# A change to a kernel

A Trainium2 kernel in raw Bass for eight cores. Each change is traced through the code before it is run; then its result is given, and at the end why.

## The inputs

From the reference program:

~~~python
kernel_name = 'mk_perceiver_d1_seqx_r2_5f099f'
~~~

The reference program's inputs, by name, type and shape, before any split over the cores:

~~~text
x: float32 [32, 64, 512]
ctx_512: float32 [32, 512, 256]
L0_xattn_Wq: float32 [512, 512]
L0_xattn_bq: float32 [512]
L0_xattn_Wk: float32 [256, 512]
L0_xattn_bk: float32 [512]
L0_xattn_Wv: float32 [256, 512]
L0_xattn_bv: float32 [512]
L0_attn_Wq: float32 [512, 512]
L0_attn_bq: float32 [512]
L0_attn_gq: float32 [512]
L0_attn_betaq: float32 [512]
L0_attn_Wk: float32 [512, 512]
L0_attn_bk: float32 [512]
L0_attn_gk: float32 [512]
L0_attn_betak: float32 [512]
L0_attn_Wv: float32 [512, 512]
L0_attn_bv: float32 [512]
L0_attn_gv: float32 [512]
L0_attn_betav: float32 [512]
L0_attn_Wfq: float32 [512, 512]
L0_attn_bfq: float32 [512]
L0_attn_Wfk: float32 [512, 512]
L0_attn_bfk: float32 [512]
L0_attn_ga: float32 [512]
L0_attn_ba: float32 [512]
L0_attn_W1: float32 [512, 2048]
L0_attn_b1: float32 [2048]
L0_attn_W2: float32 [2048, 512]
L0_attn_b2: float32 [512]
L0_ffn_gate_w: float32 [512, 8]
L0_ffn_experts: float32 [8, 512, 512]
~~~

## The kernel

This version passes the check below. Parts that the changes do not touch are left out, as marked.

~~~python
import concourse.bass as bass
from concourse import mybir
from contextlib import ExitStack
CORES = 8
B, NQ, D = 32, 64, 512
BC = B // CORES
NK, KD = 512, 256
H, DH = 16, 32
MLP = 2048
E, SLOTS = 8, 8
P = 128
TOK = BC * NQ
T = TOK // P
BPT = P // NQ
DC, CC, KC = D // P, KD // P, NK // P
HC = P // DH
KVW = P + HC
ROWB = BC * HC
LN_EPS, GATE_MIN, DEN_EPS = 1e-5, 1e-6, 1e-6
SINKHORN_ROUNDS = 8
BS = BPT * SLOTS
# ... lines 22 to 43 left out
PIECES = WHOLE // PARTED
# ... lines 45 to 49 left out
for _name, _width in [("ident", P), ("block_mask", KVW), ("off_batch", TOK), ("head_of_row", H), ("row_to_feature", P),
                      ("row_is_bc", BC * DC), ("same_batch", P), ("slot_code", P), ("token_id", 1), ("probe_mask", HC),
# ... lines 52 to 54 left out
CONST_WIDTH = _at
# ... lines 56 to 88 left out
def build(nc, d, out):
# ... lines 90 to 98 left out
    with ctx:
        def sb(name, shape, dt=fp32):
            return ctx.enter_context(nc.sbuf_tensor(name, shape, dt))
        def sem(name):
            return ctx.enter_context(nc.semaphore(name))
        cst = sb("cst", [P, CONST_WIDTH])
        c = {n: cst[:, a:b] for n, (a, b) in CONST_COLS.items()}
        rows = sb("rows", [P, len(ROWS), D])
# ... lines 107 to 111 left out
        res = sb("res", [P, T, D])
# ... lines 113 to 124 left out
        oT = sb("oT", [P, 2, CC, TOK], f32r)
# ... lines 126 to 130 left out
        area = sb("area", [P, 2 * BC * NK * CC])
        HALF = BC * NK * CC
        ctxs = area[:, 0:HALF].rearrange("p (b k c) -> p b k c", b=BC, k=KC)
        ctxT = area[:, HALF:2 * HALF].rearrange("p (c b k) -> p c b k", c=CC, b=BC)
        W = T * D
        at = [0]
        def place(width):
            at[0] += width
            return area[:, at[0] - width:at[0]]
        qn = place(W).rearrange("p (t f) -> p t f", t=T)
        pqT = qn.rearrange("p t f -> p (t f)").rearrange("p (c q) -> p c q", c=DC)
        kv = place(BC * DC * KVW)
        kn = kv[:, 0:W].rearrange("p (t f) -> p t f", t=T)
        kv = kv.rearrange("p (b c w) -> p b c w", b=BC, c=DC)
# ... lines 145 to 148 left out
        kept = area[:, 0:KEPT * D].rearrange("p (n f) -> p n f", n=KEPT)
        held = area[:, KEPT * D:KEPT * D + PARTED * UNIT].rearrange("p (j k f) -> p j k f", j=PARTED, k=2)
        tail_at = KEPT * D + PARTED * UNIT
        wonT = area[:, tail_at:tail_at + 2 * T * P].rearrange("p (g t r) -> p g t r", g=2, t=T)
        routedT = area[:, tail_at + 2 * T * P:tail_at + 2 * T * P + DC * T * ROUTED].rearrange("p (k r) -> p k r", k=DC)
# ... lines 154 to 156 left out
        on = place(W).rearrange("p (t f) -> p t f", t=T)
# ... lines 158 to 161 left out
        s0kv = place(BC * DC * HC).rearrange("p (b c h) -> p b c h", b=BC, c=DC)
        aT = sb("aT", [P, CC * TOK])
        o32 = aT[:, :].rearrange("p (t c) -> p t c", t=T)
        aT = aT[:, :].rearrange("p (c q) -> p c q", c=CC)
# ... lines 166 to 170 left out
        probe = sb("probe", [P, DC, BC])
# ... lines 172 to 176 left out
        s0in = sb("s0in", [P, T, BPT * DC])
# ... lines 178 to 180 left out
        RB = BPT * DH
        by_row = c["ident"][0:RB, 0:RB].rearrange("p (b r) -> p r b", b=BPT)[:, 0:R, :]
# ... lines 183 to 191 left out
        spare_T = pT[:, :, :, :].rearrange("p t k q -> p (t k q)")
        routed = (spare_T[:, 0:D], spare_T[:, D:D + WIDTH])
        def native(u):
            return (g32.rearrange("p s f q -> p (s f q)"), spare, spare_T)[U_W1.index(u)]
        def half(u, w):
            if u in BORROWED:
                return (qT, kT)[u - U_EXP][:, w].rearrange("p c q -> p (c q)")
            return ring[:, slot_of(u), w, :]
        gate_of = sb("gate_of", [P, R])
        NORMS = ["x", "x1", "q", "k", "v", "o", "y"]
        bn_all = sb("bn_all", [P, len(NORMS), T, 9])
        bn = {n: bn_all[:, i] for i, n in enumerate(NORMS)}
        mv = {n: sb("mv_" + n, [P, T, 2]) for n in NORMS}
        rstd = {n: sb("rstd_" + n, [P, T]) for n in NORMS}
        banks = ctx.enter_context(nc.psum_tensor("banks", [P, 8, 512], fp32))
        col_inv = banks[:, 1, 2 * R:3 * R]
        row_sum = banks[:, 1, 3 * R:3 * R + T]
        XT_BANKS = {"x": (2, 3), "x1": (2, 3), "o": (6, 4), "y": (6, 7)}
        XT_NTH = {"x": 0, "x1": 1, "o": 2, "y": 3}
        GATE_BANK = 0
        RAW_BANK = 1
        S0_BANKS = (5, 1)
        s0_of = [banks[:, b, 2:3] for b in S0_BANKS]
        XQ_BANKS, XK_BANKS = (0, 1, 6, 7), slice(2, 4)
        Q_BANKS, K_BANKS, V_BANKS = (0, 4), (1, 5), (6, 2)
        QT_BANKS, KT_BANKS = (7, 3), (0, 4)
        LOGIT_BANKS, FK_BANKS = QT_BANKS, K_BANKS
        FQ_BANKS = (5, 4)
        KV_PAIRS = ((0, 6), (2, 4))
        ND_PAIRS = (0, 2)
        ON_BANKS = (7, 5)
        H1_BANKS = (0, 1, 7, 5)
        EXPERT_BANKS = (4, 5, 6, 7)
        GATHER_BANKS, ROUTED_BANKS, WON_BANK = (0, 2), (3, 0), 1
        SCATTERS = [(0, 0, PIECES), (1, 0, PIECES // 2), (1, PIECES // 2, PIECES)]
        def piece(n):
            return slice(n * WIDTH, (n + 1) * WIDTH)
        def scattered(t, a, b):
            return banks[:, t * PIECES + a:t * PIECES + b, 0:WIDTH]
        def bank(k):
            return banks[:, k, :]
        def two_banks(k):
            return banks[:, k:k + 2, 0:2 * KVW].rearrange("p a (k w) -> p a k w", k=2)
        def split(ap, n):
            return ap.rearrange("p (a b) -> p a b", a=n)
        def bc(ap, n, shape):
            return ap.unsqueeze(n).broadcast_to(shape)
        def chunks(ap):
            return split(ap, 2)
        def logits_of(t):
            b = bank(LOGIT_BANKS[t])
            return b[:, 0:P], b[:, P:P + 1]
        def scores_of(t):
            b = bank(LOGIT_BANKS[t])
            return b[:, 2 * P:2 * P + H], b[:, 3 * P:3 * P + BPT * DC]
        def q_bank(f):
            return bank(XQ_BANKS[f])[:, 0:TOK]
        def tile_cols(t):
            return slice(t * P, (t + 1) * P)
# ... lines 251 to 257 stand in the diff
        lo_dve, lo_pool = sem("lo_dve"), sem("lo_pool")
        unit_mm = sem("unit_mm")
        tile0_mm = sem("tile0_mm")
        mv_ready = {n: sem("mv_ready_" + n) for n in NORMS}
        rstd_ready = {n: sem("rstd_ready_" + n) for n in NORMS}
        norm_ready = {n: sem("norm_ready_" + n) for n in NORMS}
        dve_chain, pool_chain = sem("dve_chain"), sem("pool_chain")
        zeroed, idle_ready = sem("zeroed"), sem("idle_ready")
        bias_high, bias_ready, vec_high, vec_pairs = (sem(n) for n in ("bias_high", "bias_ready", "vec_high", "vec_pairs"))
        quads_ready = sem("quads_ready")
        gs_mm, raw_mm, raw_ready, mean_ready = (sem(n) for n in ("gs_mm", "raw_mm", "raw_ready", "mean_ready"))
        xn_added, res_ready = [sem(f"xn_added{t}") for t in range(T)], sem("res_ready")
        xT_mm, xT_hi, xT_lo = sem("xT_mm"), sem("xT_hi"), sem("xT_lo")
        qT_hi, qT_lo = sem("qT_hi"), sem("qT_lo")
        aT_ready, s0_mm, s0_ready = sem("aT_ready"), sem("s0_mm"), sem("s0_ready")
        sc_mm, abias_ready, probs_ready, rl_ready = (sem(n) for n in ("sc_mm", "abias_ready", "probs_ready", "rl_ready"))
        pT_mm, pT_ready, pv_mm, o_ready = (sem(n) for n in ("pT_mm", "pT_ready", "pv_mm", "o_ready"))
        oT_mm, oT_hi, oT_lo = sem("oT_mm"), sem("oT_hi"), sem("oT_lo")
        x1_ready, x2_ready = sem("x1_ready"), sem("x2_ready")
        QT_mm, QT_hi, QT_lo = sem("QT_mm"), sem("QT_hi"), sem("QT_lo")
        KT_mm, KT_hi, KT_lo = sem("KT_mm"), sem("KT_hi"), sem("KT_lo")
        ones_set, zero_done = sem("ones_set"), sem("zero_done")
        tanh_0, tanh_q, pq_ready = sem("tanh_0"), sem("tanh_q"), sem("pq_ready")
        tanh_k, pk_ready = sem("tanh_k"), sem("pk_ready")
        pm_ready, lg_mm, lm_ready, exp_ready = sem("pm_ready"), sem("lg_mm"), sem("lm_ready"), sem("exp_ready")
        score_ready, ex_mm, a32_ready = sem("score_ready"), sem("ex_mm"), sem("a32_ready")
        kv_mm, kv_block, kv_ready, nd_mm = sem("kv_mm"), sem("kv_block"), sem("kv_ready"), sem("nd_mm")
        g_raw, g_ready = sem("g_raw"), sem("g_ready")
        gl_mm, gates_ready = sem("gl_mm"), sem("gates_ready")
        cs_mm, sink_done, gates_mm, picks_ready, picks_mm = (
            sem(n) for n in ("cs_mm", "sink_done", "gates_mm", "picks_ready", "picks_mm"))
        kept_ready, added, x3_ready, out_done = (sem(n) for n in ("kept_ready", "added", "x3_ready", "out_done"))
        in_gathered = [sem(f"in_gathered{i}") for i in range(2)]
        won_zeroed, chosen_ready, won_ready, won_mm, wonT_ready = (
            sem(n) for n in ("won_zeroed", "chosen_ready", "won_ready", "won_mm", "wonT_ready"))
        gather_mm, routedT_ready, routed_mm, routed_ready, scatter_mm = (
            sem(n) for n in ("gather_mm", "routedT_ready", "routed_mm", "routed_ready", "scatter_mm"))
        def wait_low(eng, u):
            on_pool = u in POOL_UNITS
            eng.wait_ge(lo_pool if on_pool else lo_dve, len([v for v in split_upto(u) if (v in POOL_UNITS) == on_pool]))
        def wait_high(eng, u):
            if u == U_XQ:
                eng.wait_ge(first_high, 1)
            else:
                eng.wait_ge(hi_split, len(split_upto(u)) - 1)
        def wait_unit(eng, u):
            if u in NATIVE:
                eng.wait_ge(in_native, 16 * (U_W1.index(u) + 1))
            else:
                eng.wait_ge(in_unit[in_stage(u)], 16 * (SPLIT.index(u) // STAGES + 1))
        NTH = {"x_v": 1, "q": 2, "k": 3, "v": 4, "fk": 5, "w2": 6, "experts": 7}
        LAST_UNIT = {"x_v": U_XV, "q": U_Q + 1, "k": U_K + 1, "v": U_V + 1, "fk": U_FK + 1, "w2": U_EXP - 1}
        def wait_tile(eng, n, t):
            if t == 0:
                eng.wait_ge(tile0_mm, NTH[n])
            else:
                eng.wait_ge(unit_mm, finished(LAST_UNIT[n]))
        def whole(i, j):
            if i == 0:
                return rows[:, 2 * j:2 * j + 2, :] if j < WHOLE else held[:, j - WHOLE]
            return split(stage[:, second_half(j), :], 2)
        def wait_expert(eng, e, t):
            if t == 0:
                eng.wait_ge(tile0_mm, NTH["experts"] + e)
            else:
                eng.wait_ge(unit_mm, U_EXP + 2 * (e + 1))
        def low(eng, u):
            wait_high(eng, u)
            return eng.tensor_tensor(half(u, 1), stage[:, in_stage(u), :], half(u, 0).bitcast(fp32), ALU.subtract)
        block = ctx.enter_context(nc.Block())
        @block.sync
        def _(sp):
            def unit(u):
                if u in NATIVE:
                    if u == U_W1[0]:
                        sp.wait_ge(pT_mm, T)
                        sp.wait_ge(pv_mm, T)
                    sp.dma_start(native(u), d["weights"][u]).then_inc(in_native, 16)
                else:
                    n = SPLIT.index(u)
                    if n >= STAGES:
# ... lines 339 to 352 stand in the diff
                sp.dma_start(area[:, part], d["ctx"][:, part]).then_inc(in_ctx[t], 16)
                if t == 0:
                    sp.dma_start(cst[:, P:CONST_WIDTH], d["consts"][:, P:CONST_WIDTH]).then_inc(in_const, 16)
                    sp.wait_ge(xT_mm, T)
                    for q in range(QUADS):
                        sp.dma_start(bias_raw[q * DH:q * DH + 2, :], d["bias"][q]).then_inc(in_bias, 16)
            for u in range(4, 8):
                unit(u)
            sp.dma_start(rows[:, :, :], d["rows"].partition_broadcast(P)).then_inc(in_rows, 16)
            for u in LOADED[8:]:
                unit(u)
            for t in range(T):
                sp.wait_ge(norm_ready["o"], t + 1)
            for j in range(GATHERED):
                sp.dma_start(whole(0, j), d["weights"][U_GATHERED + j].rearrange("p (k f) -> p k f", k=2))\
                    .then_inc(in_gathered[0], 16)
            for j in range(GATHERED):
                wait_low(sp, SPLIT[len(SPLIT) + j - STAGES])
                sp.dma_start(whole(1, j), d["weights"][U_GATHERED + GATHERED + j].rearrange("p (k f) -> p k f", k=2))\
                    .then_inc(in_gathered[1], 16)
            for n, (t, a, b) in enumerate(SCATTERS):
                part = slice(a * WIDTH, b * WIDTH)
                sp.wait_ge(x3_ready, n + 1)
                sp.dma_start(out[t][:, part], res[:, t, part]).then_inc(out_done, 16)
            sp.wait_ge(out_done, 16 * len(SCATTERS))
        @block.gpsimd
        def _(pool):
            count = [0]
            def edge(ins):
                ins.then_inc(pool_chain, 1)
                count[0] += 1
                return count[0]
            def rsqrt(n, t):
                pool.wait_ge(mv_ready[n], t + 1)
                pool.tensor_tensor(rstd[n][:, t:t + 1], mv[n][:, t, 1:2], minus_half[:, :], ALU.pow)\
                    .then_inc(rstd_ready[n], 1)
            done = [0]
            def lows(upto):
                for u in split_upto(upto)[done[0]:]:
                    if u in POOL_UNITS:
                        low(pool, u).then_inc(lo_pool, 1)
                done[0] = len(split_upto(upto))
            def quads():
                pool.wait_ge(in_const, 16)
                for q in range(QUADS):
                    pool.tensor_scalar(quad_of[:, q, :], c["ones"], c["block_mask"][:, P + q:P + q + 1], None, ALU.mult)\
                        .then_inc(quads_ready, 1)
            def add_norm(t):
                pool.wait_ge(norm_ready["x1"], t + 1)
                pool.tensor_tensor(res[:, t, :], res[:, t, :], xn[:, t, :], ALU.add).then_inc(xn_added[t], 1)
            v = edge(pool.memset(minus_half[:, :], -0.5))
            pool.memset(pm[:, :, :, :], 0.0).then_inc(zeroed, 1)
            pool.wait_ge(pool_chain, v)
            for t in range(T):
                rsqrt("x", t)
            lows(0)
            pool.wait_ge(vec_high, 1)
            pool.tensor_tensor(bk_pair[:, :, 1], col["x_bk"], bk_pair[:, :, 0].bitcast(fp32), ALU.subtract).then_inc(vec_pairs, 1)
            lows(3)
            quads()
            lows(4)
            rsqrt("x1", 0)
            lows(6)
            rsqrt("x1", 1)
            pool.wait_ge(pv_mm, T)
            pool.memset(sv[:, :, :, P:KVW], 1.0).then_inc(ones_set, 1)
            def residual(t):
                pool.wait_ge(norm_ready["o"], t + 1)
                pool.wait_ge(xn_added[t], 1)
                pool.tensor_tensor(res[:, t, :], res[:, t, :], on[:, t, :], ALU.add).then_inc(res_ready, 1)
            rsqrt("q", 0)
            lows(8)
            rsqrt("k", 0)
            lows(9)
            rsqrt("q", 1)
            lows(12)
            rsqrt("k", 1)
            lows(10)
            rsqrt("v", 0)
            lows(11)
            rsqrt("v", 1)
            add_norm(1)
            lows(U_W1[3])
            lows(U_W1[3] + 1)
            rsqrt("o", 0)
            lows(U_W1[3] + 3)
            rsqrt("o", 1)
            residual(0)
            residual(1)
            pool.wait_ge(unit_mm, finished(U_W1[EARLY - 1]))
            pool.memset(won, 0.0).then_inc(won_zeroed, 1)
            lows(U_EXP - 1)
            for t in range(T):
# ... lines 446 to 453 stand in the diff
                for u in upto[done[0]:]:
                    wait_unit(act, u)
                    if freed_by(u) >= 0:
                        act.wait_ge(unit_mm, finished(freed_by(u)))
                    act.copy(half(u, 0), stage[:, in_stage(u), :]).then_inc(hi_split, 1)
                done[0] = max(done[0], len(upto))
            def high_halves(dst, t, bk, mm, nth, ready):
                act.wait_ge(mm, nth)
                for i in range(2):
                    act.copy(dst[:, 0, 2 * i:2 * i + 2, tile_cols(t)], split(bank(bk), DC)[:, 2 * i:2 * i + 2, :])\
                        .then_inc(ready, 1)
            def norm_high(n, t):
                high_halves(xT, t, XT_BANKS[n][t], xT_mm, XT_NTH[n] * T + t + 1, xT_hi)
            norm_high("x", 0)
            norm_high("x", 1)
            highs(1)
            act.wait_ge(in_cols, 16)
            act.copy(bk_pair[:, :, 0], col["x_bk"]).then_inc(vec_high, 1)
            highs(2)
            for u in range(2):
                act.wait_ge(unit_mm, U_XQ + u + 1)
                for o in range(2):
                    f = 2 * u + o
                    act.activation(qT[:, 0, f, :], q_bank(f), ACT.Identity,
                                   bias=col["x_bq"][:, f:f + 1]).then_inc(qT_hi, 1)
            act.activation(phi0[:, :], col["bfk"], ACT.Tanh).then_inc(tanh_0, 1)
            act.wait_ge(unit_mm, U_XK + 1)
            act.copy(aT, banks[:, XK_BANKS, 0:TOK]).then_inc(aT_ready, 1)
            def cross_probs(t):
                act.wait_ge(abias_ready, t + 1)
                act.activation(probs[:, t, :], bank(6 + t), ACT.Exp, bias=abias[:, t:t + 1],
                               accum_out=lsum[:, t:t + 1]).then_inc(probs_ready, 1)
            def probs_copy(t):
                act.wait_ge(pT_mm, t + 1)
                act.copy(pT[:, t], split(bank(2 + t), KC)).then_inc(pT_ready, 1)
            def attended_copy(t):
                act.wait_ge(pv_mm, t + 1)
                act.wait_ge(rl_ready, t + 1)
                act.activation(o32[:, t, :], bank(t)[:, 0:KD], ACT.Copy, scale=rl[:, t:t + 1]).then_inc(o_ready, 1)
            def attended_high(t):
                act.wait_ge(oT_mm, t + 1)
                act.copy(oT[:, 0, :, tile_cols(t)], split(bank(2 + t)[:, 0:CC * P], CC)).then_inc(oT_hi, 1)
            highs(3)
            cross_probs(0)
            probs_copy(0)
            cross_probs(1)
            act.wait_ge(in_const, 16)
            act.wait_ge(in_bias, 16 * QUADS)
            for i in range(2):
                act.activation(bias[:, i * D:(i + 1) * D], bias_raw[:, i * D:(i + 1) * D], ACT.Copy, scale=c["bias_sign"])\
                    .then_inc(bias_high, 1)
            attended_copy(0)
            probs_copy(1)
            attended_high(0)
            highs(5)
            attended_copy(1)
# ... lines 510 to 516 stand in the diff
                high_halves(qT, t, QT_BANKS[t], QT_mm, t + 1, QT_hi)
            def keys_high(t):
                high_halves(kT, t, KT_BANKS[t], KT_mm, t + 1, KT_hi)
            def probe_exp(t):
                act.wait_ge(lm_ready, t + 1)
                lw, s0_exp = logits_of(t)
                act.activation(lw, lw, ACT.Exp, bias=lneg[:, t, 1:2], accum_out=lsm[:, t, 0:1])
                act.activation(s0_exp, lneg[:, t, 1:2], ACT.Exp).then_inc(exp_ready, 1)
            def key_features(t):
                wait_tile(act, "fk", t)
                act.activation(pk[:, t, :], bank(FK_BANKS[t]), ACT.Tanh).then_inc(tanh_k, 1)
            def query_features(u):
                act.wait_ge(unit_mm, finished(U_FQ + u))
                halves = chunks(bank(FQ_BANKS[u]))
                for o in range(2):
                    f = 2 * u + o
                    ins = act.activation(halves[:, o, :], halves[:, o, :], ACT.Tanh, bias=col["bfq"][:, f:f + 1])
                ins.then_inc(tanh_q, 1)
                act.wait_ge(tanh_q, u + 1)
                act.activation(pqT[:, 2 * u:2 * u + 2, :], halves, ACT.Identity, bias=1.0).then_inc(pq_ready, 1)
            def second_blocks(t):
                act.wait_ge(kv_mm, t + 1)
                for h in range(HC):
                    act.activation(kv[:, t * BPT + 1, :, h * DH:(h + 1) * DH].rearrange("p (a k) w -> p a k w", a=2),
                                   two_banks(KV_PAIRS[t][1])[:, :, :, h * DH:(h + 1) * DH], ACT.Copy,
                                   scale=c["block_mask"][:, P + h:P + h + 1]).then_inc(kv_block, 1)
            def attended_T(t):
                act.wait_ge(xn_added[t], 1)
                act.wait_ge(xT_mm, XT_NTH["o"] * T + t + 1)
                for i in range(2):
                    act.copy(raw_T[:, t, 2 * i:2 * i + 2], split(bank(XT_BANKS["o"][t]), DC)[:, 2 * i:2 * i + 2]).then_inc(a32_ready, 1)
            queries_high(0)
            highs(12)
            keys_high(0)
            highs(13)
            queries_high(1)
            highs(11)
            probe_exp(0)
            key_features(0)
            keys_high(1)
            highs(U_W1[3])
            query_features(0)
            second_blocks(0)
            probe_exp(1)
            highs(U_W1[3] + 1)
            query_features(1)
            highs(U_W1[3] + 2)
            key_features(1)
            attended_T(0)
            second_blocks(1)
            norm_high("o", 0)
            highs(U_W1[3] + 4)
            attended_T(1)
            norm_high("o", 1)
            highs(STAGES + U_FK + 1)
            for u in range(MLP_UNITS):
                act.wait_ge(unit_mm, finished(U_W1[u]))
                if u >= 2:
                    act.wait_ge(g_ready, u - 1)
                for o in range(2):
# ... lines 577 to 580 left out
                highs(splittable(U_W1[u] - (u < EARLY)))
# ... lines 582 to 585 left out
            highs(U_GATHERED - 1)
# ... lines 587 to 604 left out
        def _(dve):
# ... lines 606 to 642 left out
            def norm_low(n, t):
                low_halves(xT, t, XT_BANKS[n][t], xT_hi, XT_NTH[n] * T + t, xT_lo)
# ... lines 645 to 648 left out
            for t in range(T):
                dve.wait_ge(in_x[t], 16)
                stats("x", t, res[:, t, :])
            for t in range(T):
                norm("x", t, xn[:, t, :], res[:, t, :])
            wait_unit(dve, U_XQ)
            dve.tensor_copy(half(U_XQ, 0), stage[:, in_stage(U_XQ), :]).then_inc(first_high, 1)
            norm_low("x", 0)
            norm_low("x", 1)
# ... lines 658 to 685 left out
            def attended_low(t):
                dve.wait_ge(oT_hi, t + 1)
                dve.tensor_tensor(oT[:, 1, :, tile_cols(t)], split(bank(2 + t)[:, 0:CC * P], CC),
                                  oT[:, 0, :, tile_cols(t)].bitcast(fp32), ALU.subtract).then_inc(oT_lo, 1)
            for i in range(2):
                dve.wait_ge(bias_high, i + 1)
                part = slice(i * D, (i + 1) * D)
# ... lines 693 to 697 left out
            stats("x1", 0, bank(4))
            norm("x1", 0, xn[:, 0, :], bank(4))
            attended_low(1)
            dve.wait_ge(norm_ready["x1"], 1)
            dve.tensor_tensor(res[:, 0, :], bank(4), xn[:, 0, :], ALU.add).then_inc(xn_added[0], 1)
            norm_low("x1", 0)
            wait_tile(dve, "x_v", 1)
            dve.tensor_tensor(res[:, 1, :], bank(5), res[:, 1, :], ALU.add).then_inc(x1_ready, 1)
            dve.wait_ge(x1_ready, 1)
            stats("x1", 1, res[:, 1, :])
            norm("x1", 1, xn[:, 1, :], res[:, 1, :])
# ... lines 709 to 726 left out
            def probes(t):
                pairs = slice(t * BPT, (t + 1) * BPT)
                dve.wait_ge(QT_mm, t + 1)
                v = edge(dve.tensor_reduce(probe[:, :, pairs], bank(QT_BANKS[t]).rearrange("p (c b q) -> p c b q", c=DC, b=BPT),
# ... lines 731 to 733 left out
                dve.tensor_tensor(pm[:, t, :, t * BPT * HC:(t + 1) * BPT * HC].rearrange("p c (b h) -> p c b h", b=BPT),
                                  bc(probe[:, :, pairs], 3, [P, DC, BPT, HC]),
                                  c["probe_mask"].unsqueeze(1).unsqueeze(1).broadcast_to([P, DC, BPT, HC]), ALU.mult)\
                    .then_inc(pm_ready, 1)
            def probe_max(t):
                lw, _ = logits_of(t)
                dve.wait_ge(lg_mm, t + 1)
                after(edge(dve.tensor_tensor(lw, lw, c["off_batch"][:, tile_cols(t)], ALU.add)))
                after(edge(dve.tensor_reduce(lneg[:, t, 0:1], lw, AX, ALU.max)))
                dve.tensor_scalar(lneg[:, t, 1:2], lneg[:, t, 0:1], 0.0, -1.0, ALU.max, ALU.mult).then_inc(lm_ready, 1)
            def probe_scores(t):
                lw, s0_exp = logits_of(t)
                dve.wait_ge(exp_ready, t + 1)
                after(edge(dve.tensor_tensor(lsm[:, t, 2:3], lsm[:, t, 0:1], s0_exp, ALU.add)))
                after(edge(dve.reciprocal(lsm[:, t, 3:4], lsm[:, t, 2:3])))
                dve.tensor_scalar(lm[:, tile_cols(t)], lw, lsm[:, t, 3:4], None, ALU.mult)
                mine = slice(t * BPT * DC, (t + 1) * BPT * DC)
                dve.scalar_tensor_tensor(s0in[:, t, :], s0_exp.broadcast_to([P, BPT * DC]), lsm[:, t, 3:4],
                                         c["row_is_bc"][:, mine], ALU.mult, ALU.mult).then_inc(score_ready, 1)
            def weighted_keys(t):
                score, by_batch = scores_of(t)
                dve.wait_ge(ex_mm, t + 1)
                after(zk_done)
                s0_done = edge(dve.tensor_tensor(
                    s0kv[:, t * BPT:(t + 1) * BPT], bc(by_batch.rearrange("p (b c) -> p b c", b=BPT), 3, [P, BPT, DC, HC]),
                    zero_key[:, :, :].unsqueeze(1).broadcast_to([P, BPT, DC, HC]), ALU.mult))
                dve.wait_ge(tanh_k, t + 1)
                by_head = pk[:, t, :].rearrange("p (h e) -> p h e", h=H)
                dve.scalar_tensor_tensor(by_head, by_head, 1.0, bc(score, 2, [P, H, DH]), ALU.add, ALU.mult).then_inc(pk_ready, 1)
                return s0_done
            def blocks(t, s0_done):
                dve.wait_ge(kv_mm, t + 1)
                after(s0_done)
                for bt in range(BPT):
                    first = 0 if bt == 0 else P
                    if bt == 1:
                        dve.wait_ge(kv_block, HC * (t + 1))
                    found = two_banks(KV_PAIRS[t][bt])
                    sums = found[:, :, :, P:KVW]
                    after(edge(dve.tensor_tensor(sums, sums, s0kv[:, t * BPT + bt].rearrange("p (a k) h -> p a k h", a=2), ALU.add)))
                    dve.tensor_tensor(
                        kv[:, t * BPT + bt, :, first:KVW].rearrange("p (a k) w -> p a k w", a=2), found[:, :, :, first:KVW],
                        c["block_mask"][:, first:KVW].unsqueeze(1).unsqueeze(1).broadcast_to([P, 2, 2, KVW - first]), ALU.mult)\
                        .then_inc(kv_ready, 1)
            def products(t):
                return two_banks(ND_PAIRS[t])
            def inverses(t):
                dve.wait_ge(nd_mm, t + 1)
                after(edge(dve.tensor_scalar(den[:, t, :, :].rearrange("p (a k) h -> p a k h", a=2),
                                             products(t)[:, :, :, P:KVW], DEN_EPS, None, ALU.add)))
                return edge(dve.reciprocal(den[:, t, :, :], den[:, t, :, :]))
            def attended(t):
                after(inverses(t))
                for a in range(2):
                    v = edge(dve.tensor_tensor(
                        bank(ON_BANKS[t])[:, a * 256:(a + 1) * 256].rearrange("p (k h e) -> p k h e", k=2, h=HC),
                        products(t)[:, a, :, 0:P].rearrange("p k (h e) -> p k h e", h=HC),
                        bc(den[:, t, 2 * a:2 * a + 2, :], 3, [P, 2, HC, DH]), ALU.mult))
                after(v)
                stats("o", t, bank(ON_BANKS[t]))
            def attended_norm(t):
# ... lines 795 to 801 stand in the diff
            keys(0)
            project("q", 1)
            queries_low(0)
            probes(0)
            queries(1)
            keys_low(0)
            project("k", 1)
            lows(13)
            keys(1)
            probe_max(0)
            queries_low(1)
            project("v", 0)
            probe_scores(0)
            keys_low(1)
            values(0)
            s0_done = weighted_keys(0)
            probes(1)
            project("v", 1)
            values(1)
            probe_max(1)
            blocks(0, s0_done)
            probe_scores(1)
            attended(0)
            s0_done = weighted_keys(1)
            attended_norm(0)
            blocks(1, s0_done)
            norm_low("o", 0)
            attended(1)
            attended_norm(1)
            norm_low("o", 1)
            lows(STAGES + U_FK + 1)
            for u in range(MLP_UNITS):
                dve.wait_ge(g_raw, u + 1)
                if u >= G_SLOTS:
                    dve.wait_ge(unit_mm, U_W2[u - G_SLOTS] + 1)
                after(edge(dve.tensor_copy(gT[:, u % G_SLOTS, 0], g32[:, u % 2])))
                dve.tensor_tensor(gT[:, u % G_SLOTS, 1], g32[:, u % 2], gT[:, u % G_SLOTS, 0].bitcast(fp32), ALU.subtract)\
                    .then_inc(g_ready, 1)
                lows(splittable(U_W1[u] - (u < EARLY)))
            def x2(t):
                wait_tile(dve, "w2", t)
                dve.wait_ge(res_ready, t + 1)
                dve.tensor_tensor(res[:, t, :], bank(2 + t), res[:, t, :], ALU.add).then_inc(x2_ready, 1)
                dve.wait_ge(x2_ready, t + 1)
                stats("y", t, res[:, t, :])
            def y_norm(t):
                norm("y", t, y[:, t, :], res[:, t, :])
            def gate_mean(t):
                dve.wait_ge(rstd_ready["y"], t + 1)
                dve.tensor_scalar(mean_part[:, t, :], gate_sum[:, :], mv["y"][:, t, 0:1], rstd["y"][:, t:t + 1], ALU.mult, ALU.mult)\
                    .then_inc(mean_ready, 1)
            def gate_values(t):
                dve.wait_ge(mean_ready, t + 1)
                dve.wait_ge(gl_mm, t + 1)
                return edge(dve.scalar_tensor_tensor(gates[:, t * E:(t + 1) * E], bank(GATE_BANK)[:, t * E:(t + 1) * E],
                                                     rstd["y"][:, t:t + 1], mean_part[:, t, :], ALU.mult, ALU.subtract))
            dve.wait_ge(gs_mm, 1)
            after(edge(dve.tensor_reduce(gate_sum[:, :], bank(GATE_BANK)[:, T * E:(T + DC) * E].rearrange("p (c e) -> p e c", c=DC),
                                         AX, ALU.add)))
            x2(0)
# ... lines 862 to 866 left out
            norm_low("y", 0)
# ... lines 868 to 872 left out
            for r in range(SINKHORN_ROUNDS):
# ... lines 874 to 880 left out
                if r == 1:
                    norm_low("y", 1)
# ... lines 883 to 887 left out
            dve.tensor_tensor(picks[0:RB].rearrange("p (r b s) -> p r b s", r=R, b=BPT),
                              top_f[0:RB].unsqueeze(1).unsqueeze(1).broadcast_to([RB, R, BPT, SLOTS]),
                              bc(by_row, 3, [RB, R, BPT, SLOTS]), ALU.mult).then_inc(picks_ready, 1)
# ... lines 891 to 912 left out
            for i, n in enumerate(ADD_ORDER):
# ... lines 914 to 922 left out
                dve.scalar_tensor_tensor(res[:, t, :], product, gate_of[:, t * E + e:t * E + e + 1], res[:, t, :],
                                         ALU.mult, ALU.add).then_inc(added, 1)
                last[t] = i + 1
            for n, (t, a, b) in enumerate(SCATTERS):
                part = split(res[:, t, a * WIDTH:b * WIDTH], b - a)
# ... lines 928 to 931 left out
        def _(pe):
# ... lines 933 to 963 left out
                pe.wait_ge(bias_ready, i // QUADS + 1)
                pe.wait_ge(quads_ready, q + 1)
                pe.matmul(out_, quad_of[:, q, :], bias[:, at:at + D], start=first, stop=False)
            def moving(u, out_, x, first=False, last=True, between=lambda k: None, ready=lambda l: None):
                wait_high(pe, u)
                for n, (w, l) in enumerate(PARTS):
                    if w == 0:
                        ready(l)
                    else:
                        wait_low(pe, u)
                    for k in range(2):
                        ins = pe.matmul(out_, x(l, k), half(u, w)[:, k * D:(k + 1) * D],
                                        start=(first and k == 0 and n == 0), stop=(last and k == 1 and n == len(PARTS) - 1))
                        between(2 * n + k)
                return ins
            def projection(u, t, bks, xT_, bias_=None, ready=lambda l, i: None, between=lambda: None, within=lambda k: None):
                if bias_ is not None:
                    add_bias(bank(bks[t]), bias_)
                for i in range(2):
                    ins = moving(u + i, bank(bks[t]), lambda l, k: xT_[:, l, 2 * i + k, tile_cols(t)], last=(i == 1),
                                 ready=lambda l: ready(l, i), between=lambda k: within(6 * i + k))
                    if t == T - 1:
                        ins.then_inc(unit_mm, 1)
                    if i == 0:
                        between()
                if t == 0:
                    ins.then_inc(tile0_mm, 1)
            def norm_transposes(n, t, bk, src, mm):
                pe.wait_ge(norm_ready[n], t + 1)
                transposes(bk, lambda k: src[:, t, k * P:(k + 1) * P], DC).then_inc(mm, 1)
            def x_transposes(n, t, src):
                norm_transposes(n, t, XT_BANKS[n][t], src, xT_mm)
            def half_ready(n, t, i, l=1):
                pe.wait_ge(xT_lo if l == 1 else xT_hi, 2 * (XT_NTH[n] * T + t) + i + 1)
            def both_ready(n):
                def ready(l, k):
                    if k % 2 == 0:
                        half_ready(n, T - 1, k // 2, l)
                return ready
            pe.wait_ge(idle_ready, 1)
            def load_up(n, bk=7):
                for _ in range(n):
                    pe.matmul(bank(bk), res[:, 0, 0:P], res[:, 0, :], start=True, stop=True)
            keep_clock(8)
            pe.wait_ge(in_x[0], 16)
            load_up(1)
            pe.wait_ge(in_ident, 16)
            pe.matmul(bank(4), ident, res[:, 0, :], start=True, stop=False)
            for t in range(T):
                x_transposes("x", t, xn)
            load_up(1)
            for u in range(2):
                stationary(U_XQ + u, [q_bank(2 * u + o) for o in range(2)], xT, both_ready("x") if u == 0 else lambda l, k: None,
                           BY_PART if u == 0 else BY_OUTPUT)
            def by_key_bias(t):
                for k in range(DC):
                    for l in range(2):
                        ins = pe.matmul(bank(S0_BANKS[t])[:, 0:2], qT[:, l, k, tile_cols(t)], bk_pair[:, k, :],
                                        start=(k == 0 and l == 0), stop=(k == DC - 1 and l == 1))
                ins.then_inc(s0_mm, 1)
# ... lines 1024 to 1032 stand in the diff
                        ins = pe.matmul(bank(6 + t)[bt * NQ:(bt + 1) * NQ, :], aT[:, k, b * NQ:(b + 1) * NQ], ctxT[:, k, b, :],
                                        start=(k == 0), stop=(k == CC - 1))
                ins.then_inc(sc_mm, 1)
            by_key_bias(1)
            def probs_transposes(t):
                pe.wait_ge(probs_ready, t + 1)
                transposes(2 + t, lambda k: probs[:, t, k * P:(k + 1) * P], KC).then_inc(pT_mm, 1)
            def probs_context(t, chunks=range(KC)):
                pe.wait_ge(in_ctx[t], 16)
                pe.wait_ge(pT_ready, t + 1)
                for k in chunks:
                    for bt in range(BPT):
                        ins = pe.matmul(bank(t)[bt * NQ:(bt + 1) * NQ, 0:KD], pT[:, t, k, bt * NQ:(bt + 1) * NQ],
                                        ctxs[:, t * BPT + bt, k, :], start=(k == 0), stop=(k == KC - 1))
                if k == KC - 1:
                    ins.then_inc(pv_mm, 1)
            def attended_transposes(t):
                pe.wait_ge(o_ready, t + 1)
                transposes(2 + t, lambda k: o32[:, t, k * P:(k + 1) * P], CC).then_inc(oT_mm, 1)
            def attended_values(t):
                moving(U_XV, bank(4 + t), lambda l, k: oT[:, l, k, tile_cols(t)],
                       ready=lambda l: pe.wait_ge((oT_hi, oT_lo)[l], t + 1))\
                    .then_inc(unit_mm if t == T - 1 else tile0_mm, 1)
            probs_transposes(0)
            probs_context(0)
            probs_transposes(1)
            add_bias(bank(4), "x_bv", first=False)
            attended_transposes(0)
            add_bias(bank(5), "x_bv")
            probs_context(1, range(KC // 2))
            attended_values(0)
            probs_context(1, range(KC // 2, KC))
            add_bias(bank(Q_BANKS[0]), "bq")
            attended_transposes(1)
            add_bias(bank(K_BANKS[0]), "bk")
            add_bias(bank(V_BANKS[0]), "bv")
            x_transposes("x1", 0, xn)
            attended_values(1)
            pe.wait_ge(xn_added[0], 1)
            add_bias(bank(Q_BANKS[1]), "bq")
            def query_transposes(t):
                norm_transposes("q", t, QT_BANKS[t], qn, QT_mm)
            def key_transposes(t):
                norm_transposes("k", t, KT_BANKS[t], kn, KT_mm)
            def probe_logits(t):
                pe.wait_ge(pm_ready, t + 1)
                pe.wait_ge(KT_lo, 2 * (t + 1))
                lw, _ = logits_of(t)
                for l in range(2):
                    for k in range(DC):
                        ins = pe.matmul(lw[k * DH:(k + 1) * DH, :], pm[:, t, k, :], kT[:, l, k, tile_cols(t)].bitcast(fp32),
                                        start=(l == 0), stop=(l == 1))
                ins.then_inc(lg_mm, 1)
            def token_scores(t):
                pe.wait_ge(score_ready, t + 1)
                score, by_batch = scores_of(t)
                pe.matmul(score, lm[:, tile_cols(t)], c["head_of_row"], start=True, stop=True)
                pe.matmul(by_batch, c["row_to_feature"], s0in[:, t, :], start=True, stop=True).then_inc(ex_mm, 1)
            def key_features(t, within=lambda k: None):
                if t == 1:
# ... lines 1093 to 1099 left out
            def keys_by_values(t):
# ... lines 1101 to 1105 left out
                for k in range(DC):
                    for bt in range(BPT):
# ... lines 1108 to 1111 left out
            def by_queries(t, u):
                pe.wait_ge(pq_ready, u + 1)
                pe.wait_ge(kv_ready, BPT * (t + 1))
                pe.wait_ge(kv_block, HC * (t + 1))
                for k in range(2 * u, 2 * u + 2):
                    for bt in range(BPT):
                        b = t * BPT + bt
# ... lines 1119 to 1134 left out
            projection(U_Q, 0, Q_BANKS, xT, ready=lambda l, i: half_ready("x1", 0, i, l))
            add_bias(bank(V_BANKS[1]), "bv")
            projection(U_K, 0, K_BANKS, xT, between=lambda: x_transposes("x1", 1, xn))
            projection(U_Q, 1, Q_BANKS, xT, ready=lambda l, i: half_ready("x1", 1, i, l))
# ... lines 1139 to 1186 left out
            def raw_transposes(t):
                pe.wait_ge(x2_ready, t + 1)
                transposes(RAW_BANK, lambda k: res[:, t, k * P:(k + 1) * P], DC).then_inc(raw_mm, 1)
# ... lines 1190 to 1209 left out
            def routing(n):
# ... lines 1211 to 1223 left out
                if n == LAST_ROUND + 6:
                    pe.wait_ge(sink_done, SINKHORN_ROUNDS)
                    for b in range(BPT):
# ... lines 1227 to 1283 left out
            def from_parted(t, pieces):
                for n in pieces:
                    mine = slice(n * P // PIECES, (n + 1) * P // PIECES)
                    ins = pe.matmul(scattered(t, n, n + 1)[:, 0, :], wonT[mine, 1, t, :], routed[1][mine, :], start=False, stop=True)
# ... lines 1288 to 1295 left out
def constants():
# ... lines 1297 to 1304 left out
    b, hd, real = rest // HC % BC, rest % HC, rest < ROWB
# ... lines 1306 to 1310 left out
    put("row_is_bc", real[:, None] & ((b * DC + chunk)[:, None] == np.arange(BC * DC)[None, :]))
# ... lines 1312 to 1319 left out
def kernel(**inputs):
# ... lines 1321 to 1345 left out
    rows = np.stack([vector(n) for n in ROWS])
# ... lines 1347 to 1349 left out
    consts = constants()
    maps = []
    for core in range(CORES):
        x = a["x"][core * BC:(core + 1) * BC].reshape(T, P, D)
        cx = a["ctx_512"][core * BC:(core + 1) * BC]
        ctx = cx.reshape(BC, KC, P, KD).transpose(2, 0, 1, 3).reshape(P, BC * NK * CC)
        ctxT = cx.reshape(BC, NK, CC, P).transpose(3, 2, 0, 1).reshape(P, BC * NK * CC)
        maps.append({"in_x": np.ascontiguousarray(x), "in_ctx": np.ascontiguousarray(ctx), "in_ctxT": np.ascontiguousarray(ctxT),
                     "in_weights": weights, "in_cols": cols, "in_rows": rows, "in_bias": bias, "in_consts": consts})
# ... lines 1359 to 1364 left out
    return np.concatenate([r["out"].reshape(BC, NQ, D) for r in results], 0)
~~~

## The check

Each version is built for the chip and then run in the instruction-level simulator with its race detector on. The run must end, and the outputs must be finite and agree with the reference within bounds. A version can fail by a data race, a semaphore race, a deadlock, NaN or inf, wrong values, a read of memory that it has not written, or a refusal by the build. The simulator fills memory that was never written with NaN and refuses most reads of bytes that still belong to an earlier tile.

## Change 1, to the kernel above

~~~diff
--- before.py
+++ after.py
@@ -251,7 +251,7 @@
         in_x = [sem(f"in_x{t}") for t in range(T)]
         in_ident, in_const, in_cols, in_rows, in_bias = (
             sem(n) for n in ("in_ident", "in_const", "in_cols", "in_rows", "in_bias"))
-        in_ctx, in_ctxT = ([sem(f"{n}{t}") for t in range(T)] for n in ("in_ctx", "in_ctxT"))
+        in_ctx, in_ctxT = [sem(f"in_ctx{t}") for t in range(T)], sem("in_ctxT")
         in_unit = [sem(f"in_unit{s}") for s in range(STAGES)]
         in_native = sem("in_native")
         first_high, hi_split = sem("first_high"), sem("hi_split")
@@ -339,14 +339,13 @@
                         wait_low(sp, SPLIT[n - STAGES])
                     sp.dma_start(stage[:, in_stage(u), :], d["weights"][u]).then_inc(in_unit[in_stage(u)], 16)
             sp.dma_start(res[:, 0, :], d["x"][0]).then_inc(in_x[0], 16)
+            sp.dma_start(res[:, 1, :], d["x"][1]).then_inc(in_x[1], 16)
+            sp.dma_start(cst[:, 0:P], d["consts"][:, 0:P]).then_inc(in_ident, 16)
             unit(0)
             unit(1)
             sp.dma_start(cols[:, :], d["cols"]).then_inc(in_cols, 16)
             unit(2)
-            for t in range(T):
-                mine = slice(t * BPT, (t + 1) * BPT)
-                sp.dma_start(ctxT[:, :, mine, :], d["ctxT"].rearrange("p (c b k) -> p c b k", c=CC, b=BC)[:, :, mine, :])\
-                    .then_inc(in_ctxT[t], 16)
+            sp.dma_start(area[:, HALF:2 * HALF], d["ctxT"]).then_inc(in_ctxT, 16)
             unit(3)
             for t in range(T):
                 part = slice(t * HALF // T, (t + 1) * HALF // T)
@@ -446,8 +445,6 @@
                 rsqrt("y", t)
         @block.scalar
         def _(act):
-            act.dma_start(res[:, 1, :], d["x"][1]).then_inc(in_x[1], 16)
-            act.dma_start(cst[:, 0:P], d["consts"][:, 0:P]).then_inc(in_ident, 16)
             done = [0]
             def highs(upto):
                 upto = split_upto(min(upto, U_GATHERED - 1))[1:]
@@ -510,7 +507,7 @@
             attended_high(1)
             highs(6)
             norm_high("x1", 0)
-            highs(8)
+            highs(7)
             norm_high("x1", 1)
             highs(9)
             def queries_high(t):
@@ -795,7 +792,6 @@
                 b = bank(ON_BANKS[t])
                 scale("o", t, on[:, t, :], b, "ba", centre("o", t, b, b, "ga"))
             project("q", 0)
-            dve.wait_ge(in_rows, 16)
             norm_low("x1", 1)
             queries(0)
             project("k", 0)
@@ -1024,9 +1020,9 @@
             stationary(U_XK, [banks[:, XK_BANKS][:, o, 0:TOK] for o in range(2)], qT, lambda l, k: pe.wait_ge((qT_hi, qT_lo)[l], k + 1), BY_INPUT)
             pe.wait_ge(vec_pairs, 1)
             by_key_bias(0)
+            pe.wait_ge(in_ctxT, 16)
             pe.wait_ge(aT_ready, 1)
             for t in range(T):
-                pe.wait_ge(in_ctxT[t], 16)
                 for k in range(CC):
                     for bt in range(BPT):
                         b = t * BPT + bt
~~~

### Trace

1. The diff, hunk by hunk.
   - Semaphores: `in_ctxT` goes from two semaphores to one. `in_ctx` stays a list of two.
   - Sync queue: `res[:, 1, :]` and the identity columns `cst[:, 0:P]` now load here. The two strided `ctxT` loads become one load of `area[:, HALF:2 * HALF]`.
   - Scalar queue: those two loads are removed from the head.
   - Scalar: `highs(8)` before `norm_high("x1", 1)` becomes `highs(7)`. `highs(9)` stays after it.
   - Vector: `dve.wait_ge(in_rows, 16)` is removed between `project("q", 0)` and `norm_low("x1", 1)`.
   - Tensor: one `pe.wait_ge(in_ctxT, 16)` before the score loop replaces a wait per tile.

2. Does the name change leave a broken producer or consumer? The generator over `("in_ctx", "in_ctxT")` becomes a tuple of a list and a semaphore. `in_ctx[t]` is still indexed by `.then_inc(in_ctx[t], 16)` and by `probs_context`. The only printed uses of `in_ctxT` are the new increment and the new wait. One DMA adds 16 once, and the wait asks for 16. No second DMA shares the semaphore, so a partial count cannot meet it.

3. Does the merged load put the same bytes in place? BC = 4, NK = 512, CC = 2, so HALF = 4 * 512 * 2 = 4096 elements. `ctxT` is `area[:, 4096:8192]` viewed as c = 2, b = 4, k = 512, with c outermost. The old loads took batches 0..1 and then 2..3 out of the same c, b, k order in DRAM. The whole range is contiguous on both sides, and the host builds `(3, 2, 0, 1)` reshaped to `BC * NK * CC` = 4096 columns. Shapes and layout match.

4. Does the score loop read `ctxT` only after it lands? At t = 0, k = 0, bt = 0 it reads `ctxT[:, 0, 0, :]`. At t = 1, k = 1, bt = 1 it reads `ctxT[:, 1, 3, :]`. Both come after the single wait for 16, which covers every batch. The wait is later in completion time for tile 0 but stricter. The loads before it on the sync queue need no score result, so the DMA is issued without a cycle. The sync engine's `xT_mm` wait comes after this DMA, and the transposes need only x and the identity.

5. Are the moved loads still waited for? `in_x[1]` is waited by the vector engine in `dve.wait_ge(in_x[t], 16)` for t = 1 before `stats`. The identity is waited for by `pe.wait_ge(in_ident, 16)` before the first identity matmul. The other constants load separately into columns P onwards, with no overlap. Destinations and semaphores are unchanged, and a sync DMA is legal for both. Neither load sits behind a sync wait. These close.

6. Can `highs(7)` starve the tensor engine? From `wait_high`, unit u needs `len(split_upto(u)) - 1` increments, and `highs` drops the first unit, so the argument appears inclusive: `highs(7)` makes units through 7. Next comes `norm_high("x1", 1)`, which waits for `xT_mm` at XT_NTH 1 * 2 + 1 + 1 = 4. That fourth increment is `x_transposes("x1", 1, xn)`, called between the two units of `projection(U_K, 0, ...)`. Before it, the tensor engine needs the Q units and the first K unit. `highs(5)`, `highs(6)` and `highs(7)` follow the load order; U_Q, U_K and their numbers are set in left-out lines, but the earlier high halves are required no later than before.

7. Could a low half of unit 8 now close a cycle? The pool calls `lows(8)` after `rsqrt("x1", 1)` and `rsqrt("q", 0)`. If it waits for high 8, that high now waits for the x1 transposes of tile 1. Those need `norm_ready["x1"]` at 2, whose rstd the pool has already issued, and low halves through `lows(6)`. The vector engine has issued `norm("x1", 1, ...)` before `project("q", 0)`. `highs(9)` then produces unit 8 and the count goes on in the same order. No cycle appears in the printed lines.

8. What did the removed vector wait cover? The writer is `sp.dma_start(rows[:, :, :], d["rows"].partition_broadcast(P)).then_inc(in_rows, 16)`, issued after units 4 to 7. It fills `rows`, the gain and bias vectors for the norms. The affine norm calls name rows, for example `scale("o", t, on[:, t, :], b, "ba", centre("o", t, b, b, "ga"))`. The bodies of `queries`, `keys`, `values`, `centre` and `scale` are left out, but "ga" and "ba" name vectors by column, and the wait stood just before `queries(0)`, the first of the affine norms. No other `in_rows` wait is printed.

9. Does some other chain order that DMA before the vector reads? `norm_low("x1", 1)` waits for `xT_hi`, which follows tensor and scalar work on units up to 7. Those units were issued before `rows`, so their semaphores say nothing about it. Later units, such as 8 or 9, were issued after it on the same queue, but no printed wait ahead of `queries(0)` brings their completion to the vector engine. The full count, `in_rows` at 16, would show that the rows landed. The sync engine itself never waits for `in_rows` in its printed body. Nothing closes the read.

10. Could the later overwrite of `rows` be a second exposure? `whole(0, j)` writes the gathered weights into `rows[:, 2 * j:2 * j + 2, :]` after `norm_ready["o"]`. With no `in_rows` wait, that write's order against the first fill of `rows` has to come through the waits for later units on the same queue.

11. Weighing. The merged context load and the moved x and identity loads close, and the shifted high halves show no cycle. The deleted wait leaves the vector reads of `rows` unordered against the DMA that fills it. The missing order stands on every schedule, and a race detector meets it at the access. The remaining doubt is a wait in the left-out norm helpers. The forecast is a data race on `rows` at the q norm of tile 0.

Verdict before the run: it fails with a data race (chance of passing: 10 in 100).

### Result

The version failed with a data race.

~~~text
RaceCondition: Single-core race (core 0)
READ(rows) without proper synchronization with prior op WRITE(rows) that updates in_rows to 16, but this READ only waited on in_rows >= 0. The prior op is SDMA packets on HWDGE queue of SP (qSPDynamicHW) engines 0,1,2,3,4,5,6,7,8,9,10,11,12,13,14,15 (#20 on engine 0).
Prior Instruction I-73 :  SP DMACopy out=[dt.float32@rows_set:[[4096, 128], [1, 4096]]] in=[dt.float32@in_rows_set:[[0, 128], [1, 4096]]] queue=qSPDynamicHW mode=Copy oob_is_err=True cce_op=AluOpType.bypass single_packet=False ant_dge_precooked=True  update:S[in_rows]+=16
Current Instruction I-585 : DVE TensorScalarPtr wait:S[mv_ready_q]>=1 out=[dt.float32@banks_set:[[4096, 128], [1, 512]]] in=[dt.float32@banks_set:[[4096, 128], [1, 512]], dt.float32@mv_q_set:[[4, 128], [1, 1]], dt.float32@rows_set:[[4096, 128], [1, 512]]] op0=AluOpType.subtract reverse0=False op1=AluOpType.mult reverse1=False apply_transpose=False is_tensor_scalar_addr=False is_scalar_tensor_tensor=True is_tensor_tensor_scan=False negate_second_output=False  update:S[dve_chain]++1
~~~

## Trying a fix

Steps 8 and 9 found this fault. The DVE read I-585 of rows waits for mv_ready_q at 1 but has in_rows only at 0, while the SP load I-73 raises in_rows to 16. The repair has to supply that wait ahead of queries(0), where the change deleted it.

~~~diff
--- before.py
+++ after.py
@@ -793,4 +793,5 @@
                 scale("o", t, on[:, t, :], b, "ba", centre("o", t, b, b, "ga"))
             project("q", 0)
+            dve.wait_ge(in_rows, 16)
             norm_low("x1", 1)
             queries(0)
~~~

With the full count of 16 met on the vector engine before queries(0), its later reads of rows are ordered after the load, and the gathered overwrite follows through norm_ready["o"]. The load waits for nothing that comes after this point, so no cycle arises. The remaining risk is a second fault hidden by the first: the shift from highs(8) to highs(7) rests on left-out unit numbers, and the single context load might meet another wait. Both look sound. Chance of passing: 88 in 100.

The patched version passed the check.

The run confirms that the wait on `in_rows` closes the race and that the merged load, the moved loads and `highs(7)` pass beside it; the patched version was not run on a chip. The patch cures the fault by taking back one line of the change. It gives up the chance that `norm_low("x1", 1)` runs before the rows land. The forecast's order for the gathered overwrite rests on the left-out bodies of `centre` and `scale`, which the o norm calls.

## Why change 1 failed

The rule that decides the case comes from the Trainium skill's page "DMA: Bandwidth & Descriptors": only the full completion count of a DMA says that its data has landed. Before the change, the vector engine's own wait for 16 protected its reads of `rows`, and the in-order vector queue carried that to the reads behind it. A chip has the same gap. Should the load be late, the vector engine would normalise with stale bytes; how often that happens is not run.

The trace in hindsight. The forecast was right, and steps 8 and 9 decided it. One wording in step 8 is inexact: the wait did not stand just before `queries(0)` but one call earlier, before `norm_low("x1", 1)`. Steps 6 and 7 rest on left-out unit numbers, and step 8 on left-out norm helpers; the message confirms the vector read of `rows`. The patched version keeps `highs(7)`, the single `in_ctxT` and the moved loads, which settles those doubts in the simulator. As for step 10, the restored wait comes ahead of the o norms, whose `norm_ready["o"]` the gathered loads wait for.

To carry over. When a reordering of loads also deletes a wait on a DMA semaphore, find every engine that reads that buffer and name another wait that implies the full count; statistics semaphores and waits for loads issued earlier on the same queue do not.
